# A change to a kernel

A Trainium2 kernel in raw Bass for eight cores. Each change is traced through the code before it is run; then its result is given, and at the end why.

## The inputs

From the reference program:

~~~python
kernel_name = 'mk_decoder_preln_d2_seqx_r8_c76c82'
~~~

The reference program's inputs, by name, type and shape, before any split over the cores:

~~~text
x: float32 [4, 256, 256]
ctx_512: float32 [4, 1601, 64]
L0_attn_W_qkvz: float32 [256, 12288]
L0_attn_W_ba: float32 [256, 64]
L0_attn_conv_w: float32 [8192, 4]
L0_attn_dt_bias: float32 [32]
L0_attn_A_log: float32 [32]
L0_attn_norm_weight: float32 [128]
L0_attn_W_out: float32 [4096, 256]
L0_xattn_Wq: float32 [2048, 256]
L0_xattn_w_kc_q: float32 [16, 128, 192]
L0_xattn_w_kc_kv: float32 [16, 128, 64]
L0_xattn_W_qr: float32 [16, 192, 64]
L0_xattn_W_kr: float32 [16, 64, 64]
L0_xattn_Wo: float32 [256, 2048]
L0_ffn_w_gate: float32 [1024, 256]
L0_ffn_w_up: float32 [1024, 256]
L0_ffn_w_down: float32 [256, 1024]
L1_attn_Wq: float32 [256, 256]
L1_attn_Wk: float32 [64, 256]
L1_attn_Wv: float32 [64, 256]
L1_attn_Wp: float32 [256, 256]
L1_xattn_Wq: float32 [256, 256]
L1_xattn_Wkv_expand: float32 [512, 64]
L1_xattn_Wout: float32 [256, 256]
L1_ffn_gate_weight: float32 [64, 256]
L1_ffn_w_gate: float32 [64, 256, 96]
L1_ffn_w_up: float32 [64, 256, 96]
L1_ffn_w_down: float32 [64, 96, 256]
~~~

## The kernel

This version passes the check below. Parts that the changes do not touch are left out, as marked.

~~~python
from contextlib import ExitStack
import concourse.bass as bass
import concourse.mybir as mybir
F32, BF16 = mybir.dt.float32, mybir.dt.bfloat16
ALU = mybir.AluOpType
ACT = mybir.ActivationFunctionType
AX_X = mybir.AxisListType.X
P = 128
CORES = 8
B, SEQ, D = 4, 256, 256
KD = D // P
C = SEQ // P
# ... lines 13 to 16 left out
class Shared:
    def __init__(self, nc, ctx):
        self.nc, self.ctx = nc, ctx
        self.x = self.sb("x", [P, C, D])
        self.xnT = self.sb("xnT", [P, KD, SEQ])
        self.ident = self.sb("ident", [P, 4, P])
        self.neghalf = self.sb("neghalf", [P, 16])
        self.sems = []
        self.bank = ctx.enter_context(nc.psum_tensor("bank", [P, 8, BANK], F32))
    def sb(self, name, shape):
        return self.ctx.enter_context(self.nc.sbuf_tensor(name, shape, F32))
    def sem(self, name):
        self.sems.append(self.nc.alloc_semaphore(name=name))
        return self.sems[-1]
# ... lines 31 to 38 left out
        def _(sp):
            sp.dma_start(m.x[:], x.rearrange("(c p) d -> p c d", p=P)).then_inc(s_load, 16)
            fetch(sp)
            sp.wait_ge(s_load, 32)
        @block.scalar
        def _(act):
            act.dma_start(m.ident[:], ident4.rearrange("p (n q) -> p n q", n=4)).then_inc(s_load, 16)
        @block.vector
        def _(dve):
            nc.vector.memset(m.neghalf[:], -0.5)
def layer_norm(nc, m, tag, tiles, fetch=None):
# ... lines 50 to 52 left out
    with ExitStack() as tmp:
        def sb(name, shape):
            return tmp.enter_context(nc.sbuf_tensor(f"{tag}_{name}", shape, F32))
# ... lines 56 to 61 left out
                def _(sp):
                    fetch(sp)
            @block.vector
            def _(dve):
                for t in tiles:
                    nc.vector.bn_stats(stat[:, t, :], m.x[:, t, :]).then_inc(s_stat, 1)
                for j, t in enumerate(tiles):
                    dve.wait_ge(s_stat, j + 1)
                    nc.vector.bn_aggr(mv[:, t, :], stat[:, t, :]).then_inc(s_mv, 1)
                dve.wait_ge(s_mv, n)
                nc.vector.tensor_scalar(vare[:, t0:t0 + n], mv[:, t0:t0 + n, 1], 1e-5, None, ALU.add).then_inc(s_eps, 1)
                dve.wait_ge(s_rstd, 1)
                for t in tiles:
                    nc.vector.tensor_scalar(xn[:, t, :], m.x[:, t, :], mv[:, t, 0:1], rstd[:, t:t + 1],
                                            ALU.subtract, ALU.mult).then_inc(s_xn, 1)
            @block.gpsimd
            def _(pool):
                pool.wait_ge(s_eps, 1)
                nc.gpsimd.tensor_tensor(rstd[:, t0:t0 + n], vare[:, t0:t0 + n], m.neghalf[:, 0:n],
                                        ALU.pow).then_inc(s_rstd, 1)
            @block.tensor
            def _(pe):
                for j, t in enumerate(tiles):
                    pe.wait_ge(s_xn, j + 1)
                    for k in range(KD):
                        last = nc.tensor.transpose(m.bank[:, t, P * k:P * k + P], xn[:, t, P * k:P * k + P],
                                                   m.ident[:, 0, :])
                    last.then_inc(s_tr, 1)
            @block.scalar
            def _(act):
                for j, t in enumerate(tiles):
                    act.wait_ge(s_tr, j + 1)
                    nc.scalar.activation(m.xnT[:, :, P * t:P * t + P],
                                         m.bank[:, t, 0:KD * P].rearrange("p (k n) -> p k n", k=KD),
                                         ACT.Copy).then_inc(s_copied, 1)
                act.wait_ge(s_copied, n)
HK, GR, HW = 16, 2, P
HV = HK * GR
TAPS = 4
J = 4
# ... lines 102 to 105 left out
class DeltaGates:
    ROWS = ROUNDS * GR * C * J
    def __init__(self, nc, m, ctx, d, gates):
# ... lines 109 to 111 left out
        def sb(name, shape, dt=F32):
            return ctx.enter_context(nc.sbuf_tensor(f"dg_{name}", shape, dt))
# ... lines 114 to 123 left out
        self.turned = m.bank[0:self.ROWS, 0, 0:P]
# ... lines 125 to 146 left out
    def vector(self, dve):
        v, s = self.nc.vector, self.s
        t, ab, ex, u, den, e0, ln = self.t, self.ab, self.ex, self.u, self.den, self.e0, self.ln
# ... lines 150 to 212 left out
        self.sem, self.n = sem, len(names)
# ... lines 214 to 219 left out
def delta_attention(nc, m, norm, d):
    s_w, s_wz = m.sem("dn_w"), m.sem("dn_wz")
    with ExitStack() as tmp:
        def sb(name, shape):
            return tmp.enter_context(nc.sbuf_tensor(f"dn_{name}", shape, F32))
# ... lines 225 to 233 left out
def delta_rounds(nc, m, d, gates, first_gates, w, wz, s_w, s_wz):
# ... lines 235 to 266 left out
    V = ["ss"] + [("e", g) for g in range(4)] + [("kd", h) for h in range(GR)]
# ... lines 268 to 278 left out
    G = ["r", "nk", "rq", "r2", "c2"]
# ... lines 280 to 318 left out
    def first(e):
# ... lines 320 to 322 left out
    with ExitStack() as tmp:
        def sb(name, shape):
            return tmp.enter_context(nc.sbuf_tensor(f"dn_{name}", shape, F32))
        cw = [sb(f"cw{s}", [P, J, NCH, TAPS]) for s in range(2)]
        wo = sb("wo", [HW, J, GR, D])
        nw = sb("nw", [HW, 1])
        ones = sb("ones", [P, P])
        rows = tmp.enter_context(nc.sbuf_tensor("dn_rows", [3, 4 * J * P], BF16))
# ... lines 331 to 347 left out
        X = sb("X", [P, 4, 4, P])
# ... lines 349 to 353 left out
        S = sb("S", [HW, GR, J, HW])
# ... lines 355 to 357 left out
        qs = sb("qs", [P, GR, J, HW])
# ... lines 359 to 365 left out
            def _(sp):
                for dst, src in ((masks, "masks"), (nw, "nw")):
                    sp.dma_start(dst[:], d["dn_" + src]).then_inc(s_cst, 16)
                for e in range(ROUNDS):
                    s = e % 2
                    sp.wait_ge(vj.sem, vj.after(e - 2, LAST_CONV))
                    sp.dma_start(cw[s][:], d["dn_cw"][e]).then_inc(s_cw[s], 16)
                    if first(e):
                        sp.wait_ge(first_gates.s["r2"], 1)
                    else:
                        sp.wait_ge(pj.sem, pj.after(e - 1, ZJ[-1]))
                        sp.dma_start(wz[:], d["dn_wz"][e]).then_inc(s_wz, 16)
                    sp.wait_ge(pm.sem, pm.after(e - 1, ("a", 3)))
                    for n in range(3):
                        sp.dma_start(rows[n:n + 1, :], first_gates.parts[4 * J * e:4 * J * e + 4 * J, n, :]).then_inc(s_rows, 16)
                    if not last_round(e):
                        sp.wait_ge(pj.sem, pj.after(e, PJ[-1]))
                        sp.dma_start(w[:], d["dn_w"][e + 1]).then_inc(s_w, 16)
                    sp.wait_ge(pm.sem, pm.after(e - 1, ("out", 3)))
                    sp.dma_start(wo[:], d["dn_wo"][e]).then_inc(s_wo, 16)
# ... lines 386 to 635 left out
                            act.wait_ge(pm.sem, pm.after(e - 2, ("qs", GR - 1)))
# ... lines 637 to 721 left out
                        pool.wait_ge(vm.sem, vm.after(e, ("ms", c, h)))
# ... lines 723 to 831 left out
                        t.tensor_tensor(qs[:, h], bank(("qs", h)), cols(eg[:, 1::C, h]), ALU.mult).then_inc(vm.sem, 1)
# ... lines 833 to 842 left out
                        dve.wait_ge(vm.sem, vm.after(e, ("qs", h)))
# ... lines 844 to 853 left out
L, LR, CQ, KW = 64, 64, 192, P
# ... lines 855 to 860 left out
def latent_attention(nc, m, tag, d, fetch_later):
    LEN = d["mla_ctxT"].shape[1]
    LT = (LEN + P - 1) // P
    LAST = LEN - (LT - 1) * P
    UNITS = HEADS * C
    PER = 2 * C
# ... lines 867 to 877 left out
     s_sc, s_nh, s_nm, s_ex, s_tot, s_rc, s_pn, s_tr, s_pa, s_pd, s_pv, s_ctc, s_y, s_x) = (
# ... lines 879 to 882 left out
    with ExitStack() as tmp:
        def sb(name, shape, dt=F32):
            return tmp.enter_context(nc.sbuf_tensor(f"mla_{name}", shape, dt))
# ... lines 886 to 889 left out
        nh, nm = sb("nh", [P, 2, 2]), sb("nm", [P, 2])
        ss, tot, rec = sb("ss", [P, 2, 3]), sb("tot", [P, 2]), sb("rec", [P, 2])
        fold = tmp.enter_context(ExitStack())
        def early(name, shape):
            return fold.enter_context(nc.sbuf_tensor(f"mla_{name}", shape, F32))
# ... lines 895 to 911 left out
        def wo(i, h): return part(tall, KW + D + L, D, i, h)
# ... lines 913 to 926 left out
        with nc.Block() as block:
            @block.sync
            def _(sp):
                fetch_rest(sp)
            @block.tensor
            def _(pe):
                for i in range(PAIRS + 3):
# ... lines 934 to 961 left out
                    if 0 <= n < PAIRS:
# ... lines 963 to 965 left out
                        for k in range(KD):
                            for h in range(2):
                                at = 2 * L * k + L * h
# ... lines 969 to 990 left out
            def _(act):
                for i in range(PAIRS + 3):
# ... lines 993 to 1009 left out
                    if n >= 0:
                        act.wait_ge(s_q, n + 1)
                        nc.scalar.activation(q2[:, 2 * n:2 * n + 2, :],
                                             m.bank[:, 4 + n % 2, :].rearrange("p (h n) -> p h n", h=2),
                                             ACT.Copy).then_inc(s_qc, 1)
            @block.vector
            def _(dve):
                def outputs(i):
                    if i < PAIRS:
                        dve.wait_ge(s_c4, i + 1)
                        nc.vector.tensor_copy(wouts[:, i, :], m.bank[:, 3, 0:D]).then_inc(s_e4, 1)
                    n = i - 2
                    if 0 <= n < PAIRS:
                        dve.wait_ge(s_c3, n + 1)
                        if n >= 2:
                            dve.wait_ge(s_q, n - 1)
# ... lines 1026 to 1029 left out
                def rotate(n):
# ... lines 1031 to 1036 left out
                    elif n == 2:
                        dve.wait_ge(s_kc, 1)
                        dve.wait_ge(s_ks, 1)
                        t.tensor_tensor(rot[:], rot[:], sw, ALU.add).then_inc(s_kt, 1)
# ... lines 1041 to 1051 left out
        PT = sb("PT", [P, 2, LT, PER * P])
        cT = sb("cT", [P, PAIRS, SEQ])
        with nc.Block() as block:
            @block.tensor
            def _(pe):
# ... lines 1057 to 1059 left out
                def scores(u):
                    head, t = u // C, u % C
                    for half in range(2):
                        if u:
                            pe.wait_ge(s_ex, 3 * (u - 1) + (1 if half == 0 else 3))
                        for c in (2 * half, 2 * half + 1):
                            rows, (at, width) = slice(L * (c % 2), L * (c % 2) + L), CHUNKS[c]
                            nc.tensor.matmul(m.bank[:, c, 0:width], q2[rows, head, P * t:P * t + P],
                                             rot[rows, at:at + width], start=True, stop=True).then_inc(s_sc, 1)
                def transposes(v):
                    pe.wait_ge(s_pn, v + 1)
                    if v:
                        pe.wait_ge(s_pa, 2 * v)
                    nc.tensor.transpose(m.bank[0:LAST, 4, 0:P], prob[:, v % 2, P * (LT - 1):LEN],
                                        m.ident[:, 0, :]).then_inc(s_tr, 1)
                    for n, tiles in enumerate(FULL):
                        if n == 0 and v:
                            pe.wait_ge(s_pd, 2 * v)
                        if n == 2:
                            pe.wait_ge(s_pd, 2 * v + 1)
# ... lines 1080 to 1083 left out
                def context(p, tiles):
                    if tiles[0] == 0:
                        pe.wait_ge(s_pa, 2 * PER * (p + 1))
                        pe.wait_ge(s_pd, 2 * PER * (p + 1))
# ... lines 1088 to 1095 left out
                    if tiles[-1] == LT - 1:
                        last.then_inc(s_pv, 1)
                def outputs(pairs):
                    for i in pairs:
                        pe.wait_ge(s_ctc, i + 1)
                        for t in range(C):
                            last = nc.tensor.matmul(m.bank[:, t, 0:D], cT[:, i, P * t:P * t + P], wouts[:, i, :],
                                                    start=(i == 0), stop=(i == PAIRS - 1))
                            if i == PAIRS - 1:
                                last.then_inc(s_y, 1)
                for u in range(UNITS + 1):
# ... lines 1107 to 1110 left out
                    if u == UNITS:
                        pe.wait_ge(s_ex, 3 * UNITS)
# ... lines 1113 to 1120 left out
            def _(pool):
                for u in range(UNITS):
                    pool.wait_ge(s_rc, u + 1)
                    nc.gpsimd.tensor_scalar(prob[:, u % 2, :], prob[:, u % 2, :], rec[:, u % 2:u % 2 + 1], 1.0,
                                            ALU.mult, ALU.mult).then_inc(s_pn, 1)
            @block.scalar
            def _(act):
                def copy(v, n):
                    act.wait_ge(s_tr, 4 * v + n + 2)
                    nc.scalar.activation(PT[:, v // PER % 2, 4 * n:4 * n + 4, P * (v % PER):P * (v % PER) + P],
                                         m.bank[:, 4 + (n + 1) % 3, :].rearrange("p (a t) -> p a t", a=4),
                                         ACT.Copy).then_inc(s_pa, 1)
                for u in range(UNITS + 1):
                    if u < UNITS:
                        act.wait_ge(s_nm, u + 1)
                        if u >= 2:
                            act.wait_ge(s_tr, 4 * u - 4)
                        bias = nm[:, u % 2:u % 2 + 1]
                        nc.scalar.activation(prob[:, u % 2, 0:CUT].rearrange("p (b n) -> p b n", b=2), m.bank[:, 0:2, 0:Q4],
                                             ACT.Exp, bias=bias, accum_out=ss[:, u % 2, 0:1]).then_inc(s_ex, 1)
                        nc.scalar.activation(prob[:, u % 2, CUT:MID], m.bank[:, 2, 0:WIDE],
                                             ACT.Exp, bias=bias, accum_out=ss[:, u % 2, 1:2]).then_inc(s_ex, 1)
                        nc.scalar.activation(prob[:, u % 2, MID:LEN], m.bank[:, 3, 1:WIDE],
                                             ACT.Exp, bias=bias, accum_out=ss[:, u % 2, 2:3]).then_inc(s_ex, 1)
                    if u:
                        v = u - 1
                        if v >= 2 * PER:
                            act.wait_ge(s_pv, v // PER - 1)
                        copy(v, 1)
                        copy(v, 2)
                    if u > PER and u % PER == 0:
                        p = u // PER - 2
                        act.wait_ge(s_pv, p + 1)
                        nc.scalar.activation(cT[:, p, :], m.bank[:, 7, 0:SEQ], ACT.Copy).then_inc(s_ctc, 1)
                act.wait_ge(s_pv, PAIRS)
                nc.scalar.activation(cT[:, PAIRS - 1, :], m.bank[:, 7, 0:SEQ], ACT.Copy).then_inc(s_ctc, 1)
            @block.vector
            def _(dve):
                for u in range(UNITS + 1):
                    if u < UNITS:
                        if u >= 2:
                            dve.wait_ge(s_ex, 3 * u - 3)
                        for half, width in enumerate((Q4, WIDE)):
                            dve.wait_ge(s_sc, 4 * u + 2 * half + 2)
                            nc.vector.tensor_reduce(nh[:, u % 2, half:half + 1], m.bank[:, 2 * half:2 * half + 2, 0:width],
                                                    mybir.AxisListType.XY, ALU.max, negate=True).then_inc(s_nh, 1)
                        dve.wait_ge(s_nh, 2 * u + 2)
                        nc.vector.tensor_tensor(nm[:, u % 2:u % 2 + 1], nh[:, u % 2, 0:1], nh[:, u % 2, 1:2],
                                                ALU.min).then_inc(s_nm, 1)
                    if u:
                        v = u - 1
                        at = slice(P * (v % PER), P * (v % PER) + P)
                        if v >= 2 * PER:
                            dve.wait_ge(s_pv, v // PER - 1)
                        dve.wait_ge(s_tr, 4 * v + 1)
                        nc.vector.tensor_copy(PT[0:LAST, v // PER % 2, LT - 1, at], m.bank[0:LAST, 4, 0:P]).then_inc(s_pd, 1)
                        dve.wait_ge(s_tr, 4 * v + 2)
                        nc.vector.tensor_copy(PT[:, v // PER % 2, 0:4, at],
                                              m.bank[:, 5, :].rearrange("p (a t) -> p a t", a=4)).then_inc(s_pd, 1)
                    if u < UNITS:
                        dve.wait_ge(s_ex, 3 * u + 3)
                        if u >= 2:
                            dve.wait_ge(s_pn, u - 1)
                        nc.vector.tensor_reduce(tot[:, u % 2:u % 2 + 1], ss[:, u % 2, :], AX_X, ALU.add).then_inc(s_tot, 1)
                        dve.wait_ge(s_tot, u + 1)
                        nc.vector.reciprocal(rec[:, u % 2:u % 2 + 1], tot[:, u % 2:u % 2 + 1]).then_inc(s_rc, 1)
                for t in range(C):
                    dve.wait_ge(s_y, t + 1)
                    nc.vector.tensor_tensor(m.x[:, t, :], m.bank[:, t, 0:D], m.x[:, t, :], ALU.add).then_inc(s_x, 1)
HIDDEN = 1024
HB = HIDDEN // P
class MlpWeights:
    def __init__(self, nc, ctx, d):
# ... lines 1194 to 1196 left out
        self.loaded = nc.alloc_semaphore(name="ffn_loaded")
# ... lines 1198 to 1200 left out
def gated_mlp(nc, m, tag, w, fetch_later):
    s_gu, s_sg, s_h, s_y, s_x = (m.sem(f"ffn_{n}") for n in ("gu", "sg", "h", "y", "x"))
    STEPS = HB // 2
    layer_norm(nc, m, tag, range(C), fetch_later)
    with ExitStack() as tmp:
        sg = tmp.enter_context(nc.sbuf_tensor("ffn_silu", [P, 2, 2, SEQ], F32))
# ... lines 1207 to 1209 left out
        with nc.Block() as block:
            @block.tensor
            def _(pe):
# ... lines 1213 to 1221 left out
                def down(e):
# ... lines 1223 to 1228 left out
                    last.then_inc(s_y, 1)
# ... lines 1230 to 1234 left out
                        down(e - 1)
            @block.scalar
            def _(act):
                for e in range(STEPS):
                    act.wait_ge(s_gu, e + 1)
                    if e >= 2:
                        act.wait_ge(s_h, e - 1)
                    nc.scalar.activation(sg[:, e % 2], two(2 * (e % 2)), ACT.Silu).then_inc(s_sg, 1)
            @block.vector
            def _(dve):
                for e in range(STEPS):
                    dve.wait_ge(s_sg, e + 1)
                    if e >= 2:
                        dve.wait_ge(s_y, e - 1)
                    nc.vector.tensor_tensor(hT[:, e % 2], two(2 * (e % 2) + 1), sg[:, e % 2], ALU.mult).then_inc(s_h, 1)
                dve.wait_ge(s_y, STEPS)
                for t in range(C):
# ... lines 1252 to 1257 stand in the diff
        self.held = {n: ctx.enter_context(nc.sbuf_tensor(f"{tag}_{n}", list(src.shape), F32))
                     for n, src in self.names.items()}
        self.loaded = nc.alloc_semaphore(name=f"{tag}_loaded")
    def load(self, eng):
        for n, src in self.names.items():
            eng.dma_start(self.held[n][:], src).then_inc(self.loaded, 16)
class ContextKeys:
    def __init__(self, nc, ctx, weights):
# ... lines 1266 to 1273 stand in the diff
        for g in range(G):
            last = nc.tensor.matmul(m.bank[:, 4 + g // 2, SEQ * (g % 2):SEQ * (g % 2) + SEQ], W["wk"][:, g, 0, 0, :],
                                    W["ctxT"][:, 0, :], start=True, stop=True)
        for c in range(C):
            last = nc.tensor.matmul(m.bank[:, 7, D * c:D * c + D], W["ctxT"][:, 0, P * c:P * c + P], W["wv"][:, 0, :],
                                    start=True, stop=True)
        last.then_inc(self.projected, 1)
    def copy(self, nc, m, act):
        act.wait_ge(self.projected, 1)
# ... lines 1283 to 1289 stand in the diff
    SCALE = float(HD) ** -0.5
    W = weights.held
# ... lines 1292 to 1300 stand in the diff
        def sb(name, shape):
# ... lines 1302 to 1329 stand in the diff
                for v in range(VERSIONS):
                    for g in range(G):
                        for k in range(KD):
                            last = nc.tensor.matmul(queries(v)[:, g], wq[:, g, k, v, :], m.xnT[:, k, own],
                                                    start=(k == 0), stop=(k == KD - 1))
                last.then_inc(s_q, 1)
                if not context:
                    for half in range(2):
                        for v in range(VERSIONS):
                            for a in range(2):
                                for k in range(KD):
                                    last = nc.tensor.matmul(keys(v, half)[:, a], wk[:, 2 * half + a, k, v, :], m.xnT[:, k, :],
                                                            start=(k == 0), stop=(k == KD - 1))
                        last.then_inc(s_k, 1)
                    for c in range(C):
                        for k in range(KD):
                            last = nc.tensor.matmul(m.bank[:, 6 + c, 0:VH * HD], m.xnT[:, k, P * c:P * c + P], wv[:, k, :],
# ... lines 1347 to 1401 stand in the diff
                if context:
# ... lines 1403 to 1409 stand in the diff
                                                    m.bank[:, 6 + c, 0:VH * HD].rearrange("p (h n) -> p h n", h=VH), ACT.Copy)
                    last.then_inc(s_vc, 1)
                    keys_of.copy(nc, m, act)
# ... lines 1413 to 1433 stand in the diff
                if not context:
                    cs = (W["cos"], W["sin"])
                    dve.wait_ge(weights.loaded, 16 * len(weights.names))
                    dve.wait_ge(s_q, 1)
                    for v in range(2):
                        last = nc.vector.tensor_tensor(qprod[:, v], queries(v), cs[v][:, own].unsqueeze(1).to_broadcast([P, G, P]),
                                                       ALU.mult)
                    last.then_inc(s_qp, 1)
                    dve.wait_ge(s_qp, 1)
                    nc.vector.tensor_tensor(qT[:], qprod[:, 0], qprod[:, 1], ALU.add).then_inc(s_qs, 1)
                    for half in range(2):
                        pair = slice(2 * half, 2 * half + 2)
                        dve.wait_ge(s_k, half + 1)
                        for v in range(2):
                            last = nc.vector.tensor_tensor(kprod[:, v, pair, :], keys(v, half),
                                                           cs[v][:].unsqueeze(1).to_broadcast([P, 2, SEQ]), ALU.mult)
                        last.then_inc(s_kp, 1)
# ... lines 1451 to 1475 stand in the diff
EXPERTS, TOP, EW = 64, 8, 96
EG = 4
SLOTS_MOE = 11
STEPS = EXPERTS // EG
GW = EG * EW
HT = GW // P
UPS = KD * 2 * GW
STEP_COLS = UPS + HT * D
class ExpertWeights:
    def __init__(self, nc, ctx, d, slots):
        self.d, self.slots = d, slots
        self.ring = ctx.enter_context(nc.sbuf_tensor("moe_ring", [P, slots, STEP_COLS], F32))
        self.loaded = [nc.alloc_semaphore(name=f"moe_loaded{s}") for s in range(slots)]
        self.route = ctx.enter_context(nc.sbuf_tensor("moe_route", [P, KD, EXPERTS], F32))
        self.route_loaded = nc.alloc_semaphore(name="moe_route_loaded")
    def load(self, eng, e):
        eng.dma_start(self.ring[:, e % self.slots], self.d["m1_w"][e]).then_inc(self.loaded[e % self.slots], 16)
# ... lines 1493 to 1498 left out
    def side(self, e, side, k):
        at = (2 * k + side) * GW
        return self.ring[:, e % self.slots, at:at + GW]
    def down(self, e, c):
        at = UPS + c * D
        return self.ring[:, e % self.slots, at:at + D]
def route(nc, m, w, weight):
    s_lg, s_cp, s_mx, s_rep, s_sel, s_sub, s_exp, s_em, s_sum, s_rec, s_w = (
        m.sem(f"rt_{n}") for n in ("lg", "cp", "mx", "rep", "sel", "sub", "exp", "em", "sum", "rec", "w"))
    with ExitStack() as tmp:
        def sb(name, shape):
            return tmp.enter_context(nc.sbuf_tensor(f"rt_{name}", shape, F32))
        lg, rest, sel, ex, em = (sb(n, [P, EXPERTS]) for n in ("logits", "rest", "sel", "ex", "em"))
        top, tot, rec = sb("top", [P, TOP]), sb("tot", [P, 1]), sb("rec", [P, 1])
        with nc.Block() as block:
            @block.tensor
            def _(pe):
                pe.wait_ge(w.route_loaded, 16)
                for k in range(KD):
                    last = nc.tensor.matmul(m.bank[:, 0, 0:EXPERTS], m.xnT[:, k, P * OWN:P * OWN + P], w.route[:, k, :],
                                            start=(k == 0), stop=(k == KD - 1))
                last.then_inc(s_lg, 1)
            @block.vector
            def _(dve):
                dve.wait_ge(s_lg, 1)
                nc.vector.tensor_copy(lg[:], m.bank[:, 0, 0:EXPERTS]).then_inc(s_cp, 1)
                dve.wait_ge(s_cp, 1)
                nc.vector.max(top[:], lg[:]).then_inc(s_mx, 1)
                dve.wait_ge(s_mx, 1)
                nc.vector.match_replace(rest[:], top[:], lg[:], NEG).then_inc(s_rep, 1)
                nc.vector.tensor_tensor(ex[:], lg[:], top[:, 0:1].to_broadcast([P, EXPERTS]), ALU.subtract).then_inc(s_sub, 1)
                dve.wait_ge(s_rep, 1)
                nc.vector.tensor_tensor(sel[:], rest[:], lg[:], ALU.not_equal).then_inc(s_sel, 1)
                dve.wait_ge(s_exp, 1)
                dve.wait_ge(s_sel, 1)
                nc.vector.tensor_tensor(em[:], ex[:], sel[:], ALU.mult).then_inc(s_em, 1)
                dve.wait_ge(s_em, 1)
                nc.vector.tensor_reduce(tot[:], em[:], AX_X, ALU.add).then_inc(s_sum, 1)
                dve.wait_ge(s_sum, 1)
                nc.vector.reciprocal(rec[:], tot[:]).then_inc(s_rec, 1)
                dve.wait_ge(s_rec, 1)
                nc.vector.tensor_scalar(weight[:], em[:], rec[:], None, ALU.mult).then_inc(s_w, 1)
                dve.wait_ge(s_w, 1)
            @block.scalar
            def _(act):
                act.wait_ge(s_sub, 1)
                nc.scalar.activation(ex[:], ex[:], ACT.Exp).then_inc(s_exp, 1)
def experts(nc, m, norm, w, out, s_out):
    s_gu, s_sg, s_wg, s_h, s_ht, s_htc, s_y, s_x = (
        m.sem(f"moe_{n}") for n in ("gu", "sg", "wg", "h", "ht", "htc", "y", "x"))
    layer_norm(nc, m, norm, [OWN])
    with ExitStack() as tmp:
        def sb(name, shape):
            return tmp.enter_context(nc.sbuf_tensor(f"moe_{name}", shape, F32))
# ... lines 1553 to 1558 left out
        with nc.Block() as block:
            @block.sync
            def _(sp):
                for e in range(w.slots, STEPS):
                    sp.wait_ge(s_y, e - w.slots + 1)
                    w.load(sp, e)
                sp.wait_ge(s_x, 1)
                sp.dma_start(out, m.x[:, OWN, :]).then_inc(s_out, 16)
                sp.wait_ge(s_out, 16)
            @block.tensor
            def _(pe):
# ... lines 1570 to 1586 left out
                def down(e):
# ... lines 1588 to 1591 left out
                    last.then_inc(s_y, 1)
# ... lines 1593 to 1600 left out
            def _(act):
                for e in range(STEPS + 1):
                    if e < STEPS:
                        act.wait_ge(s_gu, e + 1)
                        if e >= 2:
                            act.wait_ge(s_wg, e - 1)
                        nc.scalar.activation(sg[:, e % 2], side(e, 0).rearrange("p (a n) -> p a n", a=EG),
                                             ACT.Silu).then_inc(s_sg, 1)
                    if e:
                        v = e - 1
                        act.wait_ge(s_ht, v + 1)
                        if v >= 2:
                            act.wait_ge(s_y, v - 1)
                        nc.scalar.activation(hT[:, v % 2], m.bank[:, 4 + v % 2, 0:GW].rearrange("p (c t) -> p c t", c=HT),
                                             ACT.Copy).then_inc(s_htc, 1)
            @block.gpsimd
            def _(pool):
                for e in range(STEPS):
                    pool.wait_ge(s_sg, e + 1)
                    if e >= 2:
                        pool.wait_ge(s_h, e - 1)
                    nc.gpsimd.tensor_tensor(wg[:, e % 2], sg[:, e % 2],
                                            weight[:, EG * e:EG * e + EG].unsqueeze(2).to_broadcast([P, EG, EW]),
                                            ALU.mult).then_inc(s_wg, 1)
            @block.vector
            def _(dve):
                for e in range(STEPS):
                    dve.wait_ge(s_wg, e + 1)
                    if e >= 2:
                        dve.wait_ge(s_ht, e - 1)
                    nc.vector.tensor_tensor(h[:, e % 2], side(e, 1), wg[:, e % 2].rearrange("p a n -> p (a n)"),
                                            ALU.mult).then_inc(s_h, 1)
                dve.wait_ge(s_y, STEPS)
                nc.vector.tensor_tensor(m.x[:, OWN, :], m.bank[:, 6, 0:D], m.x[:, OWN, :], ALU.add).then_inc(s_x, 1)
def program(nc, d, out):
    with ExitStack() as ctx:
        m = Shared(nc, ctx)
        s_out = nc.alloc_semaphore(name="out_written")
        delta_attention(nc, m, "ln1", d)
        m.end_layer()
        with ExitStack() as late:
            mask = late.enter_context(nc.sbuf_tensor("mask", [P, SEQ], F32))
            mask_loaded = nc.alloc_semaphore(name="mask_loaded")
# ... lines 1644 to 1646 left out
            def fetch_attentions(sp):
                sp.dma_start(mask[:], d["mask"]).then_inc(mask_loaded, 16)
# ... lines 1649 to 1668 left out
def kernel(**inputs):
# ... lines 1670 to 1674 left out
    arrays = {"ident4": np.tile(np.eye(P, dtype=np.float32), (1, 4))}
    arrays["f0_gate"] = rows_first(inputs["L0_ffn_w_gate"].reshape(HB, P, D).transpose(0, 2, 1))
    arrays["f0_up"] = rows_first(inputs["L0_ffn_w_up"].reshape(HB, P, D).transpose(0, 2, 1))
    arrays["f0_down"] = inputs["L0_ffn_w_down"].T.reshape(HB, P, D).transpose(1, 0, 2)
    arrays["m1_route"] = rows_first(inputs["L1_ffn_gate_weight"].T[None])[:, 0]
    sides = [inputs[n].reshape(STEPS, EG, KD, P, EW).transpose(0, 3, 2, 1, 4).reshape(STEPS, P, KD, 1, GW)
             for n in ("L1_ffn_w_gate", "L1_ffn_w_up")]
    down = inputs["L1_ffn_w_down"].reshape(STEPS, HT, P, D).transpose(0, 2, 1, 3)
    arrays["m1_w"] = np.concatenate([np.concatenate(sides, 3).reshape(STEPS, P, UPS), down.reshape(STEPS, P, -1)], 2)
    def heads32(w, swap):
        w = w.reshape(G, GH, HD, -1)
        if swap:
            w = np.concatenate([w[:, :, HD // 2:], w[:, :, :HD // 2]], 2)
        wide = np.zeros((G, GH, 32, w.shape[3]), w.dtype)
        wide[:, :, :HD] = w
        return wide.reshape(G, P, -1).transpose(0, 2, 1)
    def versions(w):
        return np.stack([rows_first(heads32(w, s)) for s in (False, True)], 3)
    def tiles(w):
# ... lines 1694 to 1704 stand in the diff
    arrays["mla_low"] = np.concatenate([pairs(inputs["L0_xattn_W_qr"].transpose(0, 2, 1)),
                                        pairs(inputs["L0_xattn_W_kr"].transpose(0, 2, 1)), pairs(wcq[:, P:])], -1)
    arrays["mla_tall"] = np.concatenate([pairs(wcq[:, :P]), pairs(inputs["L0_xattn_Wq"].reshape(HEADS, P, D)),
                                         pairs(inputs["L0_xattn_w_kc_kv"]),
                                         pairs(inputs["L0_xattn_Wo"].T.reshape(HEADS, P, D))], -1)
    LEN = inputs["ctx_512"].shape[1]
    inv = (1.0 / np.float32(10000.0) ** (np.arange(0, L, 2, dtype=np.float32) / np.float32(L))).astype(np.float32)
    freqs = np.arange(LEN, dtype=np.float32)[:, None] * inv[None, :]
    sink = np.repeat(np.sin(freqs), 2, axis=-1)
    arrays["mla_cosT"] = np.repeat(np.cos(freqs), 2, axis=-1).T
    arrays["mla_sinT"] = np.concatenate([-sink[:, :L // 2], sink[:, L // 2:]], -1).T
    w = inputs["L0_attn_W_qkvz"].reshape(KD, P, ROUNDS, J, QKV + ZW).transpose(2, 1, 0, 3, 4)
    arrays["dn_w"], arrays["dn_wz"] = w[..., :QKV], w[..., QKV:]
    wba = inputs["L0_attn_W_ba"].reshape(D, HK, 2, GR).transpose(0, 2, 1, 3).reshape(D, 2 * HV)
    arrays["dn_wba"] = tiles(wba)
    arrays["dn_dt"], arrays["dn_alog"] = inputs["L0_attn_dt_bias"], inputs["L0_attn_A_log"]
    cw = inputs["L0_attn_conv_w"].reshape(-1, HW, TAPS)
# ... lines 1722 to 1734 left out
    for core in range(CORES):
        b, n = core // HALVES, core % HALVES
        ctx = inputs["ctx_512"][b]
# ... lines 1738 to 1756 left out
~~~

## The check

Each version is built for the chip and then run in the instruction-level simulator with its race detector on. The run must end, and the outputs must be finite and agree with the reference within bounds. A version can fail by a data race, a semaphore race, a deadlock, NaN or inf, wrong values, a read of memory that it has not written, or a refusal by the build. The simulator fills memory that was never written with NaN and refuses most reads of bytes that still belong to an earlier tile.

## Change 1, to the kernel above

~~~diff
--- before.py
+++ after.py
@@ -1252,6 +1252,7 @@
                     nc.vector.tensor_tensor(m.x[:, t, :], m.bank[:, 4 + t, 0:D], m.x[:, t, :], ALU.add).then_inc(s_x, 1)
                 dve.wait_ge(s_x, C)
 G, GH, HD = 4, 4, 16
+WIDE_HD = 32
 class AttentionWeights:
     def __init__(self, nc, ctx, tag, d, names):
         self.names = {n: d[f"{tag}_{n}"] for n in names.split()}
@@ -1266,8 +1267,8 @@
         self.weights = weights
         self.VH = weights.held["wv"].shape[2] // HD
         self.kT = ctx.enter_context(nc.sbuf_tensor("ctx_kT", [P, G, SEQ], F32))
-        self.V = ctx.enter_context(nc.sbuf_tensor("ctx_V", [P, C, self.VH, HD + 1], F32))
-        self.one, self.projected, self.copied = (nc.alloc_semaphore(name=f"ctx_{n}") for n in ("one", "projected", "copied"))
+        self.V = ctx.enter_context(nc.sbuf_tensor("ctx_V", [P, C, self.VH, WIDE_HD], F32))
+        self.zero, self.projected, self.copied = (nc.alloc_semaphore(name=f"ctx_{n}") for n in ("zero", "projected", "copied"))
     def project(self, nc, m, pe):
         W = self.weights.held
         pe.wait_ge(self.weights.loaded, 16 * len(self.weights.names))
@@ -1283,7 +1284,7 @@
         for half in range(2):
             nc.scalar.activation(self.kT[:, 2 * half:2 * half + 2, :],
                                  m.bank[:, 4 + half, :].rearrange("p (g t) -> p g t", g=2), ACT.Copy)
-        act.wait_ge(self.one, 1)
+        act.wait_ge(self.zero, 1)
         nc.scalar.activation(self.V[:, :, :, 0:HD], m.bank[:, 7, :].rearrange("p (c h n) -> p c h n", c=C, n=HD),
                              ACT.Copy).then_inc(self.copied, 1)
 def causal_attention(nc, m, norm, tag, weights, mask, mask_loaded, context, keys_of):
@@ -1292,9 +1293,9 @@
     wq, wk, wv, wo = W["wq"], W["wk"], W["wv"], W["wo"]
     VERSIONS = wq.shape[3]
     VH = wv.shape[2] // HD
-    (s_q, s_qp, s_qs, s_k, s_kp, s_kk, s_one, s_v, s_vc, s_sc, s_ms, s_nm, s_ex, s_pt, s_ptc, s_pv, s_rc, s_o,
-     s_ot, s_otc, s_y, s_x) = (m.sem(f"{tag}_{n}") for n in (
-         "q qp qs k kp kk one v vc sc ms nm ex pt ptc pv rc o ot otc y x").split())
+    (s_q, s_qp, s_qs, s_k, s_kp, s_kk, s_zero, s_v, s_vc, s_sc, s_ms, s_nm, s_ex, s_rc, s_pn, s_pt, s_pa, s_pd, s_pv,
+     s_otc, s_y, s_x) = (m.sem(f"{tag}_{n}") for n in (
+         "q qp qs k kp kk zero v vc sc ms nm ex rc pn pt pa pd pv otc y x").split())
     own = slice(P * OWN, P * OWN + P)
     layer_norm(nc, m, norm, [OWN] if context else range(C))
     with ExitStack() as tmp:
@@ -1302,28 +1303,31 @@
             return tmp.enter_context(nc.sbuf_tensor(f"{tag}_{name}", shape, F32))
         qT = sb("qT", [P, G, P])
         kT = keys_of.kT if context else sb("kT", [P, G, SEQ])
-        qprod = sb("qprod", [P, 2, G, P])
-        V = keys_of.V if context else sb("V", [P, C, VH, HD + 1])
+        V = keys_of.V if context else sb("V", [P, C, VH, WIDE_HD])
         S = sb("S", [P, G, GH, SEQ])
-        nm = sb("nm", [P, G, GH])
+        qprod = S[:, 0].rearrange("p r n -> p (r n)").rearrange("p (v g t) -> p v g t", v=2, g=G)
+        nm, tot, rec = sb("nm", [P, G, GH]), sb("tot", [P, G, GH]), sb("rec", [P, G, GH])
         PT = sb("PT", [P, 2, C, GH, P])
         kprod = PT[:].rearrange("p v c r n -> p v (c r n)").rearrange("p v (g t) -> p v g t", g=G)
-        rec = sb("rec", [P, GH, 1])
-        O = sb("O", [P, G, GH, HD])
-        OT = sb("OT", [P, KD, P])
+        OT = sb("OT", [P, G, P])
         def queries(version):
             return m.bank[:, version, :].rearrange("p (g t) -> p g t", g=G)
         def keys(version, half):
             return m.bank[:, 2 + 2 * half + version, :].rearrange("p (g t) -> p g t", g=2)
         def score(g):
-            return m.bank[:, 0:GH, SEQ * (g % 2):SEQ * (g % 2) + SEQ]
-        pv = m.bank[:, 6, 0:GH * (HD + 1)].rearrange("p (r n) -> p r n", r=GH)
+            first = GH if g == 1 else 0
+            at = SEQ if g == 3 else 0
+            return m.bank[:, first:first + GH, at:at + SEQ]
         with nc.Block() as block:
-            if not context:
-                @block.gpsimd
-                def _(pool):
-                    nc.gpsimd.memset(V[:, :, :, HD:HD + 1], 1.0).then_inc(s_one, 1)
-                    nc.gpsimd.memset(keys_of.V[:, :, :, HD:HD + 1], 1.0).then_inc(keys_of.one, 1)
+            @block.gpsimd
+            def _(pool):
+                if not context:
+                    nc.gpsimd.memset(V[:, :, :, HD:WIDE_HD], 0.0).then_inc(s_zero, 1)
+                    nc.gpsimd.memset(keys_of.V[:, :, :, HD:WIDE_HD], 0.0).then_inc(keys_of.zero, 1)
+                for g in range(G):
+                    pool.wait_ge(s_rc, g + 1)
+                    nc.gpsimd.tensor_tensor(S[:, g], S[:, g], rec[:, g].unsqueeze(2).to_broadcast([P, GH, SEQ]),
+                                            ALU.mult).then_inc(s_pn, 1)
             @block.tensor
             def _(pe):
                 pe.wait_ge(weights.loaded, 16 * len(weights.names))
@@ -1347,55 +1351,50 @@
                                                     start=(k == 0), stop=(k == KD - 1))
                     last.then_inc(s_v, 1)
                 pe.wait_ge(s_qs, 1)
-                def scores(p):
-                    if not context:
-                        pe.wait_ge(s_kk, p + 1)
-                    if p:
-                        pe.wait_ge(s_ms, 2 * p)
-                    for g in (2 * p, 2 * p + 1):
-                        for r in range(GH):
-                            rows = slice(32 * r, 32 * r + 32)
-                            last = nc.tensor.matmul(score(g)[:, r], qT[rows, g, :], kT[rows, g, :], start=True, stop=True)
-                            last.then_inc(s_sc, 1)
+                def scores(g):
+                    if not context and g < 2:
+                        pe.wait_ge(s_kk, g + 1)
+                    if not context and g == 1:
+                        pe.wait_ge(s_vc, 1)
+                    if g >= 2:
+                        pe.wait_ge(s_ms, 1)
+                    for r in range(GH):
+                        rows = slice(32 * r, 32 * r + 32)
+                        last = nc.tensor.matmul(score(g)[:, r], qT[rows, g, :], kT[rows, g, :], start=True, stop=True)
+                        last.then_inc(s_sc, 1)
                 def transposes(g):
-                    pe.wait_ge(s_ex, g + 1)
+                    pe.wait_ge(s_pn, g + 1)
                     if g == 0:
+                        pe.wait_ge(s_ms, 2)
                         pe.wait_ge(keys_of.copied, 1)
-                    if g:
-                        pe.wait_ge(s_ptc, C * g)
                     for c in range(C):
+                        if g:
+                            pe.wait_ge((s_pa, s_pd)[c], g)
                         for r in range(GH):
                             last = nc.tensor.transpose(m.bank[:, 4 + c, P * r:P * r + P], S[:, g, r, P * c:P * c + P],
                                                        m.ident[:, 0, :])
                         last.then_inc(s_pt, 1)
                 def outputs(g):
-                    pe.wait_ge(s_ptc, C * g + C)
-                    if g:
-                        pe.wait_ge(s_o, g)
-                    for r in range(GH):
-                        for c in range(C):
-                            last = nc.tensor.matmul(pv[:, r], PT[:, g % 2, c, r, :], V[:, c, (GH * g + r) * VH // (G * GH), :],
+                    for c in range(C):
+                        pe.wait_ge((s_pa, s_pd)[c], g + 1)
+                        for r in range(GH):
+                            last = nc.tensor.matmul(m.bank[WIDE_HD * r:WIDE_HD * r + WIDE_HD, 6, P * g:P * g + P],
+                                                    V[:, c, (GH * g + r) * VH // (G * GH), :], PT[:, g % 2, c, r, :],
                                                     start=(c == 0), stop=(c == C - 1))
                     last.then_inc(s_pv, 1)
-                scores(0)
+                for g in range(G):
+                    scores(g)
                 if not context:
-                    pe.wait_ge(s_kk, 2)
-                    pe.wait_ge(s_vc, 1)
+                    pe.wait_ge(s_ms, 2)
                     keys_of.project(nc, m, pe)
-                scores(1)
                 for g in range(G):
                     transposes(g)
                     if g:
                         outputs(g - 1)
                 outputs(G - 1)
-                pe.wait_ge(s_o, G)
-                for k in range(KD):
-                    last = nc.tensor.transpose(m.bank[:, 7, P * k:P * k + P],
-                                               O[:, 2 * k:2 * k + 2].rearrange("p g r n -> p (g r n)"), m.ident[:, 0, :])
-                last.then_inc(s_ot, 1)
-                pe.wait_ge(s_otc, 1)
-                for k in range(KD):
-                    last = nc.tensor.matmul(m.bank[:, 0, 0:D], OT[:, k, :], wo[:, k, :], start=(k == 0), stop=(k == KD - 1))
+                for g in range(G):
+                    pe.wait_ge(s_otc, g + 1)
+                    last = nc.tensor.matmul(m.bank[:, 0, 0:D], OT[:, g, :], wo[:, g, :], start=(g == 0), stop=(g == G - 1))
                 last.then_inc(s_y, 1)
             @block.scalar
             def _(act):
@@ -1403,7 +1402,7 @@
                     act.wait_ge(s_q, 1)
                     nc.scalar.activation(qT[:], queries(0), ACT.Copy).then_inc(s_qs, 1)
                 else:
-                    act.wait_ge(s_one, 1)
+                    act.wait_ge(s_zero, 1)
                     act.wait_ge(s_v, 1)
                     for c in range(C):
                         last = nc.scalar.activation(V[:, c, :, 0:HD],
@@ -1413,21 +1412,25 @@
                 def exponentials(g):
                     act.wait_ge(s_nm, g + 1)
                     for r in range(GH):
-                        last = nc.scalar.activation(S[:, g, r, :], S[:, g, r, :], ACT.Exp, bias=nm[:, g, r:r + 1])
+                        last = nc.scalar.activation(S[:, g, r, :], S[:, g, r, :], ACT.Exp, bias=nm[:, g, r:r + 1],
+                                                    accum_out=tot[:, g, r:r + 1])
                     last.then_inc(s_ex, 1)
                 def turned(g):
                     if g >= 2:
                         act.wait_ge(s_pv, g - 1)
-                    for c in range(C):
-                        act.wait_ge(s_pt, C * g + c + 1)
-                        nc.scalar.activation(PT[:, g % 2, c], m.bank[:, 4 + c, :].rearrange("p (r t) -> p r t", r=GH),
-                                             ACT.Copy).then_inc(s_ptc, 1)
+                    act.wait_ge(s_pt, C * g + 1)
+                    nc.scalar.activation(PT[:, g % 2, 0], m.bank[:, 4, :].rearrange("p (r t) -> p r t", r=GH),
+                                         ACT.Copy).then_inc(s_pa, 1)
+                def context_of(g):
+                    act.wait_ge(s_pv, g + 1)
+                    nc.scalar.activation(OT[:, g, :], m.bank[:, 6, P * g:P * g + P], ACT.Copy).then_inc(s_otc, 1)
                 for g in range(G):
                     exponentials(g)
-                    turned(g)
-                act.wait_ge(s_ot, 1)
-                nc.scalar.activation(OT[:], m.bank[:, 7, 0:KD * P].rearrange("p (k t) -> p k t", k=KD),
-                                     ACT.Copy).then_inc(s_otc, 1)
+                    if g:
+                        turned(g - 1)
+                turned(G - 1)
+                for g in range(G):
+                    context_of(g)
             @block.vector
             def _(dve):
                 dve.wait_ge(mask_loaded, 16)
@@ -1451,25 +1454,34 @@
                         dve.wait_ge(s_kp, half + 1)
                         nc.vector.tensor_tensor(kT[:, pair, :], kprod[:, 0, pair, :], kprod[:, 1, pair, :],
                                                 ALU.add).then_inc(s_kk, 1)
-                def softmax_in(p):
-                    dve.wait_ge(s_sc, 2 * GH * (p + 1))
-                    for g in (2 * p, 2 * p + 1):
-                        nc.vector.scalar_tensor_tensor(out=S[:, g], in0=score(g), scalar=SCALE,
-                                                       in1=mask[:].unsqueeze(1).to_broadcast([P, GH, SEQ]),
-                                                       op0=ALU.mult, op1=ALU.add).then_inc(s_ms, 1)
-                    for g in (2 * p, 2 * p + 1):
-                        dve.wait_ge(s_ms, g + 1)
-                        nc.vector.tensor_reduce(nm[:, g], S[:, g], AX_X, ALU.max, negate=True).then_inc(s_nm, 1)
-                def normalise(g):
-                    dve.wait_ge(s_pv, g + 1)
-                    nc.vector.reciprocal(rec[:], pv[:, :, HD:HD + 1]).then_inc(s_rc, 1)
-                    dve.wait_ge(s_rc, g + 1)
-                    nc.vector.tensor_tensor(O[:, g], pv[:, :, 0:HD], rec[:].to_broadcast([P, GH, HD]),
-                                            ALU.mult).then_inc(s_o, 1)
-                for p in range(G // 2):
-                    softmax_in(p)
-                for g in range(G):
-                    normalise(g)
+                def softmax_in(g):
+                    dve.wait_ge(s_sc, GH * (g + 1 if g < 2 else G))
+                    nc.vector.scalar_tensor_tensor(out=S[:, g], in0=score(g), scalar=SCALE,
+                                                   in1=mask[:].unsqueeze(1).to_broadcast([P, GH, SEQ]),
+                                                   op0=ALU.mult, op1=ALU.add).then_inc(s_ms, 1)
+                    dve.wait_ge(s_ms, g + 1)
+                    nc.vector.tensor_reduce(nm[:, g], S[:, g], AX_X, ALU.max, negate=True).then_inc(s_nm, 1)
+                def reciprocals(g):
+                    dve.wait_ge(s_ex, g + 1)
+                    nc.vector.reciprocal(rec[:, g], tot[:, g]).then_inc(s_rc, 1)
+                def turned(g):
+                    if g >= 2:
+                        dve.wait_ge(s_pv, g - 1)
+                    dve.wait_ge(s_pt, C * g + 2)
+                    nc.vector.tensor_copy(PT[:, g % 2, 1], m.bank[:, 5, :].rearrange("p (r t) -> p r t", r=GH)
+                                          ).then_inc(s_pd, 1)
+                softmax_in(0)
+                softmax_in(1)
+                reciprocals(0)
+                softmax_in(2)
+                reciprocals(1)
+                softmax_in(3)
+                turned(0)
+                reciprocals(2)
+                turned(1)
+                reciprocals(3)
+                turned(2)
+                turned(3)
                 dve.wait_ge(s_y, 1)
                 nc.vector.tensor_tensor(m.x[:, OWN, :], m.bank[:, 0, 0:D], m.x[:, OWN, :], ALU.add).then_inc(s_x, 1)
                 dve.wait_ge(s_x, 1)
@@ -1694,11 +1706,15 @@
         return w.reshape(KD, P, w.shape[1]).transpose(1, 0, 2)
     arrays["a1_wq"] = versions(inputs["L1_attn_Wq"])
     arrays["a1_wk"] = versions(np.repeat(inputs["L1_attn_Wk"].reshape(G, 1, HD, D), GH, 1))
-    arrays["a1_wv"], arrays["a1_wo"] = tiles(inputs["L1_attn_Wv"].T), tiles(inputs["L1_attn_Wp"].T)
+    def outputs32(w):
+        wide = np.zeros((G, GH, WIDE_HD, D), w.dtype)
+        wide[:, :, :HD] = w.T.reshape(G, GH, HD, D)
+        return wide.reshape(G, P, D).transpose(1, 0, 2)
+    arrays["a1_wv"], arrays["a1_wo"] = tiles(inputs["L1_attn_Wv"].T), outputs32(inputs["L1_attn_Wp"])
     arrays["x1_wq"] = rows_first(heads32(inputs["L1_xattn_Wq"], False))[:, :, :, None]
     arrays["x1_wk"] = heads32(inputs["L1_xattn_Wkv_expand"][:D], False).transpose(1, 0, 2)[:, :, None, None]
     arrays["x1_wv"] = inputs["L1_xattn_Wkv_expand"][D:].T[:, None]
-    arrays["x1_wo"] = tiles(inputs["L1_xattn_Wout"].T)
+    arrays["x1_wo"] = outputs32(inputs["L1_xattn_Wout"])
     def pairs(w):
         return w.reshape(PAIRS, 2, w.shape[1], w.shape[2]).transpose(0, 2, 1, 3).reshape(PAIRS, w.shape[1], -1)
     wcq = inputs["L0_xattn_w_kc_q"].transpose(0, 2, 1)
~~~

### Trace

1. The diff in order.
 - `WIDE_HD = 32` is added.
 - `ContextKeys.V` widens from `HD + 1` to 32, and semaphore `one` becomes `zero`.
 - The attention semaphores are renamed: `s_pa`, `s_pd` and `s_pn` are new, and `s_ptc`, `s_o` and `s_ot` are gone.
 - Buffers: V is 32 wide, `qprod` becomes a view of `S[:, 0]`, `tot` and `rec` are `[P, G, GH]`, `O` goes, and `OT` is `[P, G, P]`.
 - `score(g)`: g=0 and 2 use banks 0-3 columns 0-255, g=3 uses banks 0-3 columns 256-511, g=1 uses banks 4-7.
 - Pool memsets the padding, then scales S by `rec`.
 - PE: new `scores`, `transposes` (banks 4, 5), `outputs` (bank 6, column tiles) and projection over g.
 - ACT: `accum_out`, `turned`, `context_of`.
 - DVE: `softmax_in(g)`, `reciprocals`, `turned`.
 - Host: `outputs32` for both `wo` arrays.

2. Padding of V. Does anything read V columns 16-31 before they are written? Pool memsets `V[:, :, :, HD:WIDE_HD]` and `keys_of.V` when `context` is false. ACT waits `s_zero` before its copies, and PE waits `s_vc` at `scores(1)`. For the later layer, `keys_of.copy` waits `self.zero` and PE waits `keys_of.copied` in `transposes(0)`. Both zero regions are ordered ahead of `outputs`. Closed.

3. `qprod` as a view: `S[:, 0]` holds 4·256 = 1024 values and the view takes 2·4·128 = 1024. Its last reader is the DVE add that raises `s_qs`. `softmax_in(0)` overwrites those bytes after `s_sc >= 4`, which PE raises only after `pe.wait_ge(s_qs, 1)`. The chain closes it. `kprod` over PT is unchanged: 2·2·4·128 = 2048 = 2·4·256, and PT is first rewritten after `s_pt`.

4. Score banks.
 - `scores(0)` needs banks 0, 1 (queries, read before `s_qs`) and banks 2, 3 (first key half, `s_kk >= 1`).
 - `scores(1)` needs banks 4, 5 (`s_kk >= 2`) and 6, 7 (`s_vc >= 1`).
 - `scores(2)` and `scores(3)` wait `s_ms >= 1`, by when score(0) has been read.
 - DVE reads score(2) only at `s_sc >= 16`, so PE is not still writing score(3) in the same banks.
 - Each r has its own row tile and its own bank. `project` (banks 4-7) waits `s_ms >= 2`.
 All of these accesses are separated.

5. Waits against a cycle. PE runs T0, T1, O0, T2, O1, T3, O2, O3. ACT runs exp0, exp1, turned0, exp2, turned1, exp3, turned2, turned3, context_of 0..3. DVE runs sm0, sm1, rec0, sm2, rec1, sm3, turned0, rec2, turned1, rec3, turned2, turned3.
 - First: T0 needs `s_pn >= 1`, from rec0, from exp0, from sm0. In the first layer exp0 follows `keys_of.copy`, whose projection needs `s_ms >= 2`, from sm1.
 - Middle: T2 needs `s_pn >= 3`, `s_pa >= 2` and `s_pd >= 2`. DVE's rec2 precedes its turned1, and exp2 precedes ACT's turned1.
 - Last: turned3 needs `s_pv >= 2` (O1, issued before T3) and `s_pt` 7 or 8 (T3).
 No cycle appears.

6. Normalisation. `accum_out=tot[:, g, r:r+1]` is written by four activations and the last raises `s_ex`; the Trainium skill gives ScalarE a strict FIFO queue. DVE waits `s_ex`, Pool waits `s_rc`, PE waits `s_pn`. Pool's operands are all SBUF, with shapes `[P, 4, 256]` and `[P, 4, 1]` broadcast. Its in-place access is element for element.

7. Transpose banks. T(g) for c=0 rewrites bank 4 after `s_pa >= g`, and for c=1 bank 5 after `s_pd >= g`. ACT reads only bank 4 and DVE only bank 5. PT slot g%2 is reused after `s_pv >= g-1`, which covers O(g-2). Closed.

8. `outputs(g)` writes `m.bank[32r:32r+32, 6, 128g:128g+128]`. Each r is one quadrant. Its c=0 matmul starts and its c=1 matmul accumulates; no other group is open in that quadrant between them, and a later g clears bits but not finished data. V is `[128, 32]` and PT is `[128, 128]`, giving `[32, 128]`. Values hold. Bank 6's earlier users (V copies, score(1)) ended before `s_ms >= 2` and `s_vc`.

9. Readers of bank 6: `context_of(g)` does `act.wait_ge(s_pv, g + 1)` and then copies `m.bank[:, 6, P * g:P * g + P]` over all 128 partitions. Can PE be writing bank 6 during that copy? ACT reaches `context_of(0)` after turned3, whose wait is `s_pt >= 7`, raised at T3's c=0. PE still has T3's c=1, O2 and O3 ahead. `context_of(0)` asks only `s_pv >= 1`, which O0 met long before.

10. The same place from PE's side: does a wait in O3 hold it behind the copies? O3 waits `s_pa >= 4` and `s_pd >= 4`, the two halves of turned3. It has no wait on `s_otc`; those waits come only in the final projection, after O3. So completion of ACT's turned3 makes O3's c=0 matmuls eligible, while the next ACT instruction is `context_of(0)` on bank 6. O3 writes columns 384-511 of all four quadrants while ACT may read columns 0-127, then 128-255 and 256-383, needing `s_pv` 1, 2 and 3. Only `context_of(3)` is ordered after O3.

11. Disjoint columns do not separate them. The Trainium skill's PSUM page says TensorE writing and ScalarE reading one bank × quadrant at once collide even on different columns, and that a guard must go by bank, not address. The old code had no such overlap: `outputs(g)` waited `s_o >= g` before rewriting bank 6, and that wait left with `normalise`.

12. Remaining places. `OT[:, g, :]` with `wo[:, g, :]` gives `[128, 256]` in bank 0, free since sm3. `outputs32` yields `[P, G, D]` with zero padding rows that match the r·32+n layout. Space grows by little: V and `wo` grow while `qprod` and `O` leave.

13. Weighing: values, waits for progress and initial writes hold. The one fault is bank 6, where `context_of(0..2)` on ACT is unordered with `outputs(3)` (and the first with `outputs(2)`) on PE. The timing puts them side by side, since both are released by turned3. The forecast is a PSUM bank conflict reported as a race.

Verdict before the run: it fails with a data race (chance of passing: 9 in 100).

### Result

The version failed with a data race.

~~~text
PsumBankConflict: PSUM bank conflict (core 0): Activation READ(bank) and the earlier PE WRITE(bank) both use PSUM bank 6, partitions 0-31, and nothing orders them: the earlier instruction is PE instruction #3154 and engine Activation is only synchronized with PE instructions through #3145.
Prior Instruction I-8117 :  PE Matmult wait:S[att_pd]>=3 out=[dt.float32@bank_set+3328:[[4096, 32], [1, 128]]] in=[dt.float32@att_PT_set+512:[[2048, 128], [1, 128]], dt.float32@att_V_set+192:[[256, 128], [1, 32]]] start_tensor_calc=False stop_tensor_calc=True tile_size=(128, 32) tile_position=(0, 0) 
Current Instruction I-8181 : ACT Activation wait:S[att_pv]>=1 out=[dt.float32@att_OT_set:[[512, 128], [1, 128]]] in=[dt.float32@bank_set+3072:[[4096, 128], [1, 128]], 0, 1, 0] func=ActivationFunctionType.Copy  update:S[att_otc]++1
~~~

## Trying a fix

Steps 9 to 11 found this fault. PE #3154, waiting `att_pd>=3` and writing bank offset 3328, is `outputs(2)`, c=1, r=0. ACT's `att_pv>=1` read at 3072 is `context_of(0)`. Every bank 6 copy must wait for the last group, `s_pv >= G`.

~~~diff
--- before.py
+++ after.py
@@ -1423,5 +1423,5 @@
                                          ACT.Copy).then_inc(s_pa, 1)
                 def context_of(g):
-                    act.wait_ge(s_pv, g + 1)
+                    act.wait_ge(s_pv, G)
                     nc.scalar.activation(OT[:, g, :], m.bank[:, 6, P * g:P * g + P], ACT.Copy).then_inc(s_otc, 1)
                 for g in range(G):
~~~

All four copies now follow `outputs(3)`, and PE writes bank 6 no more in that block. Progress holds: `outputs(3)` needs only both `turned(3)` copies, which precede the new wait, and no `s_otc` wait stands before it. The columns keep their data, since later groups clear bits only. The remaining risk is a fault further on, in the context layer that this run may not have reached; its waits match on paper. Chance of passing: 91 in 100.

The patched version passed the check.

The pass confirms that copies held to `s_pv >= G` are ordered behind every bank 6 output; it does not show a chip's behaviour, since the patched version was not run on one. The patch cures the fault in both layers. What it takes away is the overlap of the first three copies with the outputs still to come, which was the fault itself. "Every bank 6 copy must wait" is too wide: the earlier V copies read bank 6 behind `s_v`. For the four context copies "must" is also too strong. A wait for `s_otc` in `outputs` would give an order too, once each copy stood in ACT's queue behind the `turned` that it depends on and ahead of any `turned` that depends on it.

## Why change 1 failed

The deciding rule, in the Trainium skill's PSUM page and the message, guards by bank and quadrant, not by column. Before the change `pe.wait_ge(s_o, g)` in `outputs` protected bank 6: each group was written only after the previous one had been read.

A chip would be harmed where the two overlap in time: that page reports an error and wrong read data even for disjoint columns (not run).

The trace in hindsight. Step 11 decided it, with 9 and 10 supplying the missing order. Step 13 falls short in "the first with `outputs(2)`": `context_of(1)` waits only `s_pv` at 2, from O1, so two copies are unordered with O2. Step 4 is false in "`project` (banks 4-7)": it writes 4, 5 and 7. Steps 10 and 13 put O3 in front, while the message names O2, a group that step 13 has only in brackets. The failing run settles that disjoint columns of one bank and quadrant conflict for the checker, and the patched version's pass that the check finds no further fault behind this one. The fault rests on no left-out line; only the order of the two attention layers, which steps 2 and 5 assume, depends on calls in `program` that are left out.

To carry over. When a change drops the wait that held a PSUM writer behind its reader and moves successive results to different columns of one bank, check every later writer of that bank against each read, by bank and quadrant.
